# Gated feed-forward, causal attention and a second feed-forward over eight sequences

A Trainium2 kernel in raw Bass, and a series of changes to it. Each change is traced through the code, then its result is given.

The kernel is written as one instruction stream per engine, and a Python function `order()` makes a single list of stages that `run` replays on each engine that has a part in them. A prologue loads the gate and up weights in eight blocks through four `RAW` buffers, scales each row by a power of two, transposes the blocks on PE into PSUM, and lets ACT and DVE store a float16 high part and a low residual. Each gate or up product is then, per chunk of the contraction, three matmuls over such parts, accumulated in PSUM. Many buffers are views of one shared `arena`, so the same bytes serve several purposes in turn. Within the block, nothing but the counting semaphores in `s` orders the engines and the DMAs against one another: a stage raises a count when it finishes, or a later stage of its engine does so for it (as `up` does for `gate`), and its readers and the next writers of its buffers wait until that count has reached a stated value.

## The inputs

The reference program's inputs, by name, type and shape:

~~~text
L0_attn_x: float32 [8, 512, 512]
L0_attn_w_qkv: float32 [512, 1536]
L0_attn_w_out: float32 [512, 512]
L0_attn_q_gain: float32 [16]
L0_ffn_w_gate: float32 [2048, 512]
L0_ffn_w_up: float32 [2048, 512]
L0_ffn_w_down: float32 [512, 2048]
~~~

## The kernel

This version passes the check below. Parts that the changes do not touch are left out, as marked.

~~~python
import concourse.bass as bass
from concourse import mybir
from concourse.alu_op_type import AluOpType as ALU
ACT = mybir.ActivationFunctionType
AX_X = mybir.AxisListType.X
RMAX = bass.bass_isa.ReduceOp.max
F32, F16, BF16, I32 = mybir.dt.float32, mybir.dt.float16, mybir.dt.bfloat16, mybir.dt.int32
P = 128
B, S, D, H = 8, 512, 512, 16
HD = D // H
HID = 2048
KC = D // P
TT = S // P
HC = HID // P
HH = H // 2
TH = S // 2
GH = 4
ST = 3 * HD
MR = 2 * GH
VW = 2 * HD + 2
YW = 2 * HD + 1
SW = P * TT * (TT + 1) // 2
LN_EPS, QK_EPS = 1e-5, 1e-6
LEAST = 2.0 ** -60
MASKED = -1e36
EXP_BITS = 0x7F800000
LN2 = 0.6931471805599453
def build(nc, x, w_qkv, w_out, q_gain, w_gate, w_up, w_down, rope, out):
    def sb(name, cols, dt):
        return nc.alloc_sbuf_tensor(name, [P, cols], dt)
    WG = sb("WG", 2 * KC * HID, F16)[:, :].rearrange("p (s k n) -> p s k n", s=2, k=KC)
    WU = sb("WU", 2 * KC * HID, F16)[:, :].rearrange("p (s k n) -> p s k n", s=2, k=KC)
    WD = sb("WD", 2 * HC * D, F16)[:, :].rearrange("p (s k n) -> p s k n", s=2, k=HC)
    WQ = sb("WQ", 2 * KC * 3 * D, F16)[:, :].rearrange("p (s k n) -> p s k n", s=2, k=KC)
    WO = sb("WO", 2 * KC * D, F16)[:, :].rearrange("p (s k n) -> p s k n", s=2, k=KC)
# ... lines 36 to 41 left out
    arena = sb("arena", at, F32)
    def words(name, first=0, n=None):
        a, size = place[name]
        n = size - first if n is None else n
        assert first + n <= size
        return arena[:, a + first:a + first + n]
    def halves(name, first=0, n=None):
        return words(name, first, n).bitcast(F16)
    xa = words("xa").rearrange("p (t d) -> p t d", t=TT)
    xb = words("xb").rearrange("p (t d) -> p t d", t=TT)
    X = [xa, xb]
    xn = [words("xn"), words("qt", 0, D)]
    xn += [WQ.rearrange("p s k n -> p (s k n)").bitcast(F32)[:, i * D:(i + 1) * D] for i in range(2)]
    XT = [halves(n).rearrange("p (s k n) -> p s k n", s=2, k=KC) for n in ("xt", "xt2")]
    YT0, YT1 = (halves("yt", 0, 2 * S).rearrange("p (s k n) -> p s k n", s=2, k=2),
                [halves(n, 0, 2 * S).rearrange("p (s k n) -> p s k n", s=2, k=2) for n in ("xt", "xt2")])
    def YT(b, hf):
        return YT1[b % 2] if hf else YT0
    QT = halves("qt").rearrange("p (h n) -> p h n", h=HH)
    KT = halves("kt").rearrange("p (h n) -> p h n", h=HH)
    V = halves("v").rearrange("p (t h c) -> p t h c", t=TT, h=HH)
    P32 = words("work", 0, SW)
    PHI = halves("work", SW, SW // 2)
    PLO = halves("work", SW + SW // 2, SW // 2)
# ... lines 66 to 70 left out
    STK = halves("work", 5 * D, HH * ST).rearrange("p (h c) -> p h c", h=2 * HH)
    fH = [words("ffn", TH * i, TH) for i in range(2)]
    HP = [[halves("ffn", 2 * TH + TH * q + TH // 2 * i, TH // 2) for q in range(2)] for i in range(2)]
    FAR = HC - 2
    far = arena[:, place["qt"][0] + D:place["qt"][0] + D + FAR * TH].bitcast(F16).rearrange("p (j s n) -> p j s n", j=FAR, s=2)
    def H2(j):
        return [far[:, j, q] for q in range(2)] if j < FAR else HP[j % 2]
    RAW = [arena[:, 2048 * (i + 1):2048 * (i + 2)].rearrange("p (i d) -> p i d", i=4) for i in range(4)]
    wide = WQ.rearrange("p s k n -> p (s k n)").bitcast(F32), WO.rearrange("p s k n -> p (s k n)").bitcast(F32)
    WD32 = [wide[q // 3][:, q % 3 * 4 * D:(q % 3 + 1) * 4 * D].rearrange("p (k n) -> p k n", n=D) for q in range(4)]
    assert at - KC * 3 * D >= place["work"][0] and place["kt"][0] + place["kt"][1] >= place["qt"][0] + D + FAR * TH
    RAWQ = arena[:, at - KC * 3 * D:at].rearrange("p (k n) -> p k n", k=KC)
    WDflat = WD.rearrange("p s k n -> p (s k n)").bitcast(F32)
    RAWD = [WDflat[:, HID * i:HID * (i + 1)] for i in range(4)]
    RAWO = words("xb")
    ident = sb("ident", P, F32)
# ... lines 87 to 89 left out
    ropet = sb("ropet", TT * 64, F32)
    ropev = ropet[:, :].rearrange("p (t c) -> p t c", t=TT)
    gain = sb("gain", 5 * H, F32)
    hscale = sb("hscale", H, F32)
# ... lines 94 to 120 left out
    psum = nc.alloc_psum_tensor("psum", [P, 8 * 512], F32)
    def ps(b, a=0, n=512):
        return psum[:, b * 512 + a:b * 512 + a + n]
    def ps16(b):
        return psum[:, b * 512:(b + 1) * 512].bitcast(F16)
    def wd_bank(m):
        return (0, 1, 2, 6, 7)[m % 5]
    QSEG = {3: 0, 2: 512, 0: 896, 1: 1024}
    KSEG = {0: 0, 1: 512, 3: 896, 2: 1024}
    QBANKS, KBANKS = ((3,), (2, 0), (1,)), ((0,), (1, 3), (2,))
    PCOLS = (slice(0, 512), slice(512, SW))
    OUT_BANK = (2, 0, 1, 2)
    names = """c_in raw0 half0 raw1 raw2 raw3 down_in qkv_in out_in c_made wscaled wsent w_tr w_hi w_lo
        dn_tr dn_st gmax_in gmax_all scales wd_hi wd_lo sel_done pro_hi pro_lo dve_pro pool_pro
        x_in0 x_in1 stored0 stored1 x1_done x2_done out_ready var_ready rstd_ready xn_done xt_ps xt_hi xt_lo
        qk_ps v_ps qs_done sq_done vhi_done vlo_done ssq_ready r_ready qn_done rope_done
        st_hi st_lo qt_ps kt_ps qt_ev kt_ev s1_ps smax_done mst_done mt_ps mt_copied mrow_done
        s2_ps exp_done cut_done phi_done plo_done pv_ps y_read ynorm_done yt_ps yt_hi yt_lo op_ps
        gu_ps tanh_done a_done gated h_hi h_lo down_done dve_chain pool_chain"""
    s = {n: nc.alloc_semaphore(n) for n in names.split()}
    STEPS = 2 * HC
    PARK = nc.dram_tensor("park", (2, TH, D), F32, kind="Internal").ap()
    EARLY, LATER = (2, 0, 1), (B - 3, 1, 0)
    HALVES = [(0, 0, 0), (0, 0, 1), EARLY, (1, 0, 0), (1, 0, 1), (0, 1, 0), (0, 1, 1), (2, 0, 0)]
# ... lines 145 to 149 left out
    def slot(b, u, th):
        return {(2, 0, 1): (1, 1), (B - 3, 2, 0): (0, 0)}.get((b, u, th), (b % 2, th))
    def x_of(b, u, t):
        p, th = slot(b, u, t // 2)
        return X[p][:, 2 * th + t % 2, :]
    def xt_of(b, u, t):
        p, th = slot(b, u, t // 2)
        return XT[p][:, :, :, th * TH + t % 2 * P:th * TH + (t % 2 + 1) * P]
# ... lines 158 to 171 left out
    def order():
# ... lines 173 to 185 left out
        def put(*stages):
            if goal["count"] is not None:
                return
            for stage in stages:
                seen[stage] = at[0]
                o.append(stage)
                held[0] = stage[0] == "values" or held[0] and stage[0] != "y out"
        def normalize(after, b, u, tiles):
            stage = {}
            for i, t in enumerate(tiles):
                for n, name in zip(PACE, ("stats", "norm", "turn", "split")):
                    stage.setdefault(3 * i + n, []).append((name, b, u, t))
            for n in range(max(stage) + 1):
                side.append((after, sorted(stage.get(n, []), key=lambda x: ("split", "turn", "norm", "stats").index(x[0]))))
        def next_side():
            _, stages = side.pop(0)
            put(*stages)
            turned[:] = [stage for stage in stages if stage[0] == "turn"]
        def beside():
            if side and at[0] >= side[0][0] and not (held[0] and "turn" in [name for name, *_ in side[0][1]]):
                next_side()
# ... lines 207 to 244 left out
        def bank3(*stages):
            while turned and goal["count"] is None:
                piece()
            put(*stages)
        def until(stage):
            while stage not in seen and goal["count"] is None:
                piece()
# ... lines 252 to 274 left out
        def maxima(b, hf, h, w):
            put(("scores max", b, hf, h))
            for bank in range(3):
                fill(w, False)
                put(("row max", b, hf, h, bank))
# ... lines 280 to 318 left out
        def out(b, w):
            put(("out part", b, 0))
            bank3(("values", b, 1, HH - 1))
            fill(w["out 0"])
            put(("y out", b, 1, HH - 1), ("y norm", b, 1, HH - 1), ("out part", b, 1))
            fill(w["out 1"])
            bank3(("y turn", b, 1, 1))
            put(("out part", b, 2))
            fill(w["out 2"])
            for t in range(TT - 1):
                put(("out", b, t), ("out residual", b, t))
            fill(w["out 3"])
            if goal["count"] is None:
                normalize(at[0], b, 2, (0, 1) if b != B - 3 else (2, 3))
            put(("out part", b, TT - 1), ("out", b, TT - 1), ("out residual", b, TT - 1))
            if b == B - 3:
                put(("store", "x2", b, 0))
                if goal["count"] is None:
                    later.append((at[0] + 3, ("load", "x", B - 1, 0)))
        def attention(b):
            w = FEW if b in SHORT else MANY
            for hf in range(2):
                projections(b, hf, w)
                heads(b, hf, w)
            out(b, w)
        put(("w scales", 0), ("w rows", 0), ("w scales", 1))
        for j in range(8):
            if j + 2 < 8:
                put(("w scales", j + 2))
            if j + 1 < 8:
                put(("w rows", j + 1))
            if j == 6:
                put(("w turn", 6, (0, 1, 2)), ("turn", 0, 0, 1), ("split", 0, 0, 1), ("w turn", 6, (3,)))
            else:
                put(("w turn", j, range(KC)))
            if j == 3:
                put(("stats", 0, 0, 0), ("stats", 0, 0, 1))
            if j == 4:
                put(("norm", 0, 0, 0), ("norm", 0, 0, 1))
            if j == 5:
                put(("turn", 0, 0, 0), ("split", 0, 0, 0))
            put(("w out", j))
        normalize(24, 0, 0, (2, 3))
        late = {n + 1: [("wd turn", n), ("wd out", n)] + [("wd max", n // 4)] * (n % 4 == 3) for n in range(HC)}
        late[3].append(("gains",))
        late[19] = [("wd scales", 0)]
        for k in range(HC):
            late[20 + k] = [("wd parts", k)]
        late.update({37 + 2 * k: [("magnitude", 0, k)] for k in range(KC)})
        late.update({45: [("magnitude", 1, 0)], 47: [("scales", 0, 0)], 50: [("weights", 1, 0)]})
        late.update({53 + 2 * g: [("pickers", g)] for g in range(GH)})
        late.update({52 + 4 * k: [("weights", 0, k)] for k in range(KC)})
        while ("split", 0, 1, 1) not in seen or at[0] < first_piece[2, 0, HC] - 12:
            piece()
# ... lines 373 to 393 left out
    LOAD, LEFT, PACE = 9, 3, (0, 2, 3, 4)
    SHORT = (0, 1, 6, 7)
    MANY = {"qk": 1.88, "qk first": 1, "ends": 3, "stack": 2, "v first": 1.25, "turned": 1, "max first": 0.4,
            "maxima": 1, "max rows": 1, "scores": 1, "exp": 1.5, "high": 1, "low": 1, "max": 1,
            "head": 1, "end": 1, "end values": 1, "out 0": 1, "out 1": 2, "out 2": 1, "out 3": 1}
    FEW = {"qk": 1, "qk first": 2, "ends": 2.4, "stack": 2, "v first": 1, "turned": 1, "max first": 0.32,
           "maxima": 1, "max rows": 1, "scores": 0.8, "exp": 1.2, "high": 0.8, "low": 0.8, "max": 0.56,
           "head": 0.56, "end": 1, "end values": 1, "out 0": 1.25, "out 1": 1.25, "out 2": 1, "out 3": 1.5}
    ORDER = order()
    norms = [stage[1:] for stage in ORDER if stage[0] == "norm"]
    place_of_norm = {norm: k for k, norm in enumerate(norms)}
    def xn_of(b, u, t):
        if (b, u) == (0, 0) and t < 2:
            return 2 + t
        return t % 2 if (b, u) in ((0, 0), (B - 1, 2)) else 0
    def tile_no(b, hf, t):
        return (2 * b + hf) * TT + t
    def head_no(b, hf, h):
        return b * H + hf * HH + h
    def group_no(b, hf, g):
        return head_no(b, hf, g * GH) // GH
    def half_done(b, f, th):
        same = [h for h in HALVES if h[1] == f]
        return ("out_ready" if f else "x1_done"), 2 * same.index((b, f, th)) + 2
    LOADS = [[("x", b, 0) for b in range(B)] + [("x2", B - 3, 0)],
             [("x", 0, 1), ("x", 2, 1), ("x", 1, 1), ("x1", 2, 1)] + [("x", b, 1) for b in range(3, B)]]
    STORES = [[("out", b, 0) for b in range(B - 3)] + [("x2", B - 3, 0), ("out", B - 2, 0), ("out", B - 3, 0), ("out", B - 1, 0)],
              [("x1", 2, 1)] + [("out", b, 1) for b in range(B)]]
    def loaded(what):
        th = 0 if what in LOADS[0] else 1
        return f"x_in{th}", 16 * (LOADS[th].index(what) + 1)
    def stored(what):
        th = 0 if what in STORES[0] else 1
        return f"stored{th}", 16 * (STORES[th].index(what) + 1)
    def run(stages):
        for stage in ORDER:
            if stage[0] in stages:
                stages[stage[0]](*stage[1:])
    with nc.Block() as block:
        @block.sync
        def _(sp):
            def half_of(batch, th):
                return batch[th * TH:(th + 1) * TH, :].rearrange("(t p) d -> p t d", p=P)
            for j in range(8):
                w = (w_gate if j < 4 else w_up)[(j % 4) * 512:(j % 4 + 1) * 512, :].rearrange("(i p) d -> p i d", p=P)
                if j >= 4:
                    sp.wait_ge(s["w_tr"], j - 3)
                if j == 0:
                    for i in (0, 2):
                        sp.dma_start(RAW[0][:, i:i + 2, :], w[:, i:i + 2, :]).then_inc(s["raw0" if i == 0 else "half0"], 16)
                else:
                    sp.dma_start(RAW[j % 4], w).then_inc(s[f"raw{j % 4}"], 16)
                if j == 3:
                    for th in range(2):
                        sp.dma_start(xa[:, 2 * th:2 * th + 2, :], half_of(x[0], th)).then_inc(s[f"x_in{th}"], 16)
                    sp.dma_start(ropev, rope.rearrange("(t p) c -> p t c", p=P)).then_inc(s["c_in"], 16)
                    sp.dma_start(gain[:, 0:H], q_gain.rearrange("(a n) -> a n", a=1).broadcast_to([P, H])).then_inc(s["c_in"], 16)
            for t in range(4):
                sp.dma_start(RAWD[t], w_down[t * P:(t + 1) * P, :]).then_inc(s["down_in"], 16)
            sp.dma_start(RAWQ, w_qkv.rearrange("(k p) n -> p k n", p=P)).then_inc(s["qkv_in"], 16)
            sp.wait_ge(s["w_tr"], 8)
            sp.dma_start(RAWO.rearrange("p (k n) -> p k n", k=KC), w_out.rearrange("(k p) n -> p k n", p=P)).then_inc(s["out_in"], 16)
            sp.wait_ge(s["pro_lo"], 1)
            sp.wait_ge(s["xn_done"], TT)
            sp.dma_start(xb[:, 0:2, :], half_of(x[1], 0)).then_inc(s["x_in0"], 16)
            sp.dma_start(xb[:, 2:4, :], half_of(x[2], 1)).then_inc(s["x_in1"], 16)
            def store(kind, b, th):
                what = kind, b, th
                if kind == "out":
                    name, k = half_done(b, 1, th)
                    sp.wait_ge(s[name], k)
                    (p, at), to = slot(b, 2, th), half_of(out[b], th)
                elif kind == "x1":
                    name, k = half_done(b, 0, th)
                    sp.wait_ge(s[name], k)
                    (p, at), to = slot(b, 0, th), PARK[0].rearrange("(t p) d -> p t d", p=P)
                else:
                    sp.wait_ge(s["x2_done"], TT * b + 2 * th + 2)
                    (p, at), to = (b % 2, th), PARK[1].rearrange("(t p) d -> p t d", p=P)
                sp.dma_start(to, X[p][:, 2 * at:2 * at + 2, :]).then_inc(s[stored(what)[0]], 16)
            def load(kind, b, th):
                what = kind, b, th
                if kind == "x1":
                    name, k = stored(what)
                    sp.wait_ge(s[name], k)
                    gone, at, of = ("out", 0, 1), (b % 2, th), PARK[0].rearrange("(t p) d -> p t d", p=P)
                elif kind == "x2":
                    name, k = stored(what)
                    sp.wait_ge(s[name], k)
                    gone, at, of = ("out", B - 2, 0), slot(b, 2, th), PARK[1].rearrange("(t p) d -> p t d", p=P)
                else:
                    gone = {(1, 1): ("x1", 2, 1), (B - 1, 0): ("x2", B - 3, 0)}.get((b, th), ("out", b - 2, th))
                    at, of = slot(b, 0, th), half_of(x[b], th)
                name, k = stored(gone)
                sp.wait_ge(s[name], k)
                p, half = at
                sp.dma_start(X[p][:, 2 * half:2 * half + 2, :], of).then_inc(s[loaded(what)[0]], 16)
            run({"store": store, "load": load})
            for th in range(2):
                sp.wait_ge(s[f"stored{th}"], 16 * len(STORES[th]))
        @block.gpsimd
        def _(pool):
            n = [0]
            def link(ins):
                n[0] += 1
                ins.then_inc(s["pool_pro"], 1)
                pool.wait_ge(s["pool_pro"], n[0])
# ... lines 501 to 512 left out
            nc.gpsimd.affine_select(out=maskq[:, :], in_=maskq[:, :], compare_op=ALU.is_ge, fill=MASKED,
                                    base=0, pattern=[[-1, P]], channel_multiplier=1).then_inc(s["c_made"], 1)
            def wait(name, k):
                pool.wait_ge(s[name], k)
            turns = [0]
            def stats(b, u, t):
                pool.wait_ge(s["var_ready"], place_of_norm[b, u, t] + 1)
                nc.gpsimd.tensor_tensor(rstd[:, t:t + 1], var2[:, t:t + 1], mhalf[:, 0:1], ALU.pow).then_inc(s["rstd_ready"], 1)
            def qkv_out(b, hf, t):
                c = slice(16 * (t % 2), 16 * (t % 2) + 16)
                pool.wait_ge(s["ssq_ready"], tile_no(b, hf, t) + 1)
                nc.gpsimd.tensor_tensor(rn[:, c], ss2[:, c], mhalf[:, :], ALU.pow).then_inc(s["r_ready"], 1)
            def rotate(b, hf, t):
                pool.wait_ge(s["qn_done"], tile_no(b, hf, t) + 1)
                ev = qn[t % 2].rearrange("p (e o c) -> p e o c", o=2, c=HD)[:, :, 0, :]
                U = ropeU.rearrange("p (e c) -> p e c", c=HD)
                W = ropeV.rearrange("p (e c) -> p e c", c=HD)
                hw = HD // 2
                def table(a, w):
                    return ropev[:, t, a:a + w].unsqueeze(1).broadcast_to([P, HH, w])
# ... lines 533 to 538 left out
            def exp(b, hf, h, m):
                k = head_no(b, hf, h)
                def zero(blocks, n):
                    return nc.gpsimd.affine_select(out=blocks, in_=blocks, compare_op=ALU.is_ge, fill=0.0, base=0,
                                                   pattern=[[0, n], [1, P]], channel_multiplier=-1)
# ... lines 544 to 547 left out
                else:
                    zero(P32[:, 0:P].unsqueeze(1), 1).then_inc(s["cut_done"], 1)
            def wd_scales(*_):
                pool.wait_ge(s["gmax_in"], 1)
                nc.gpsimd.partition_all_reduce(gall[:, 0:1], gmax[:, 0:1], P, RMAX).then_inc(s["gmax_all"], 1)
            def scales(*_):
                pool.wait_ge(s["gmax_in"], 3)
                nc.gpsimd.partition_all_reduce(gall[:, 1:3], gmax[:, 1:3], P, RMAX).then_inc(s["gmax_all"], 1)
            run({"stats": stats, "qk out": qkv_out, "unit": rotate, "exp": exp, "wd scales": wd_scales, "scales": scales})
        @block.scalar
        def _(act):
            def scale_rows(j):
                act.wait_ge(s["wsent"], j + 2 if j else 1)
                for i in range(4):
                    if j == 0 and i == 2:
                        act.wait_ge(s["wsent"], 2)
                    c, r = 4 * j + i, RAW[j % 4][:, i, :]
                    ins = nc.scalar.activation(r, r, ACT.Copy, scale=wscale[:, c:c + 1])
                ins.then_inc(s["wscaled"], 1)
            def w_out(j):
                act.wait_ge(s["w_tr"], j + 1)
                W = WG if j < 4 else WU
                for k in range(KC):
                    nc.scalar.activation(W[:, 0, k, (j % 4) * 512:(j % 4 + 1) * 512], ps((j % 2) * 4 + k), ACT.Copy).then_inc(s["w_hi"], 1)
            def wait(name, k):
                act.wait_ge(s[name], k)
            def wd_out(m):
                act.wait_ge(s["dn_tr"], m + 1)
                q, t = m // 4, m % 4
                nc.scalar.activation(WD32[q][:, :, t * P:(t + 1) * P], ps(wd_bank(m)).rearrange("p (k n) -> p k n", n=P), ACT.Copy).then_inc(s["dn_st"], 1)
            def wd_parts(k):
                act.wait_ge(s["scales"], 1)
                nc.scalar.activation(WD[:, 0, k, :], WD32[k // 4][:, k % 4, :], ACT.Copy, scale=pgs[:, k:k + 1]).then_inc(s["wd_hi"], 1)
            def pickers(g):
                if g == 0:
                    act.wait_ge(s["down_done"], FAR)
                ones = halves("v", 0, S)[ST:ST + MR, :].rearrange("p (a n) -> p a n", a=2)
                nc.scalar.activation(KT[ST:ST + MR, g::GH, :], ones, ACT.Copy, scale=pick[ST:ST + MR, g:g + 1]).then_inc(s["sel_done"], 1)
            def split(b, u, t):
                act.wait_ge(s["xt_ps"], place_of_norm[b, u, t] + 1)
                th = t // 2
# ... lines 589 to 608 left out
            def v_out(b, hf, t):
                act.wait_ge(s["v_ps"], tile_no(b, hf, t) + 1)
                nc.scalar.activation(V[:, t, :, HD:2 * HD], ps(1, 0, 256).rearrange("p (h c) -> p h c", c=HD),
                                     ACT.Copy, scale=2.0 ** -17).then_inc(s["vhi_done"], 1)
# ... lines 613 to 621 left out
            def stack_out(b, hf, t):
                act.wait_ge(s["qt_ps"], tile_no(b, hf, t) + 1)
                nc.scalar.activation(QT[0:ST, :, t * P:(t + 1) * P], ps16(2)[0:ST, :].rearrange("p (h n) -> p h n", h=HH),
                                     ACT.Copy).then_inc(s["qt_ev"], 1)
            def max_rows(b, hf, g):
                act.wait_ge(s["mt_ps"], group_no(b, hf, g) + 1)
                nc.scalar.activation(QT[ST:ST + MR, g * GH, :], ps16(3)[ST:ST + MR, 0:S], ACT.Copy).then_inc(s["mt_copied"], 1)
# ... lines 629 to 640 left out
            def y_turn(b, hf, g):
                act.wait_ge(s["yt_ps"], group_no(b, hf, g) + 1)
                nc.scalar.activation(YT(b, hf)[:, 0, g, :], ps(3), ACT.Copy).then_inc(s["yt_hi"], 1)
            def gated(j):
# ... lines 645 to 648 left out
                nc.scalar.activation(fH[j % 2], ps(4 + j % 2, 0, TH), ACT.Tanh, scale=tscale[:, c:c + 1]).then_inc(s["tanh_done"], 1)
            def parts(j):
                act.wait_ge(s["gated"], j + 1)
                if j >= HC:
                    act.wait_ge(s["down_done"], j - 1)
                nc.scalar.activation(H2(j)[0], fH[j % 2], ACT.Copy).then_inc(s["h_hi"], 1)
            def weights(out_, k):
                if out_:
                    act.wait_ge(s["scales"], 2)
                    nc.scalar.activation(WO[:, 0], RAWO.rearrange("p (k n) -> p k n", k=KC), ACT.Copy, scale=gscale[:, 2:3]).then_inc(s["pro_hi"], 1)
                else:
                    act.wait_ge(s["pro_lo"], 1)
                    nc.scalar.activation(WQ[:, 0, k], RAWQ[:, k], ACT.Copy, scale=gscale[:, 1:2]).then_inc(s["pro_hi"], 1)
            run({"pickers": pickers, "w rows": scale_rows, "w out": w_out, "wd out": wd_out, "wd parts": wd_parts, "split": split, "qk out": qk_out, "v out": v_out, "stack": stack, "stack out": stack_out, "max rows": max_rows,
                 "weights": weights, "exp": exp, "exp high": exp_high, "y turn": y_turn, "gated": gated, "parts": parts})
        @block.vector
        def _(dve):
            V_ = nc.vector
            n = [0]
            def link(ins):
                n[0] += 1
                ins.then_inc(s["dve_pro"], 1)
                dve.wait_ge(s["dve_pro"], n[0])
            def power_of_two(out, in_):
                link(V_.tensor_scalar(out, in_, LEAST, None, ALU.max))
                link(V_.tensor_scalar(out.bitcast(I32), out.bitcast(I32), EXP_BITS, None, ALU.bitwise_and))
            link(V_.memset(lnbias[:, :], 14 * LN2))
            def w_scales(j):
                for i in range(0, 4, 2 if j == 0 else 4):
                    if j:
                        c, rows = slice(4 * j, 4 * j + 4), RAW[j % 4]
                        dve.wait_ge(s[f"raw{j % 4}"], 16 * (j // 4 + 1))
                    else:
                        c, rows = slice(i, i + 2), RAW[0][:, i:i + 2, :]
                        dve.wait_ge(s["half0" if i else "raw0"], 16)
                    link(V_.tensor_reduce(wmax[:, c], rows, AX_X, ALU.max, apply_absolute_value=True))
                    link(V_.tensor_scalar(wpow[:, c], wmax[:, c], LEAST, 2.0 ** -13, ALU.max, ALU.mult))
                    link(V_.tensor_scalar(wpow[:, c].bitcast(I32), wpow[:, c].bitcast(I32), EXP_BITS, None, ALU.bitwise_and))
                    V_.reciprocal(wscale[:, c], wpow[:, c]).then_inc(s["wsent"], 1)
                if j == 7:
                    link(V_.tensor_scalar(tscale[:, :], wpow[:, 0:HC], 2.0 ** -10, None, ALU.mult))
                    link(V_.scalar_tensor_tensor(out=pgu[:, :], in0=wpow[:, 0:HC], scalar=2.0 ** 31, in1=wpow[:, HC:2 * HC], op0=ALU.mult, op1=ALU.mult))
            def w_out(j):
                W = WG if j < 4 else WU
                for k in range(KC):
                    dve.wait_ge(s["w_hi"], 4 * j + k + 1)
                    c = slice((j % 4) * 512, (j % 4 + 1) * 512)
                    V_.tensor_tensor(W[:, 1, k, c], ps((j % 2) * 4 + k), W[:, 0, k, c], ALU.subtract).then_inc(s["w_lo"], 1)
            def gains(*_):
                dve.wait_ge(s["c_in"], 32)
                g0, g1, g2, g3, g4 = (gain[:, i * H:(i + 1) * H] for i in range(5))
                link(V_.tensor_scalar(g1.bitcast(I32), g0.bitcast(I32), 0x7FFFFFFF, None, ALU.bitwise_and))
# ... lines 701 to 706 left out
            def wait(name, k):
                dve.wait_ge(s[name], k)
            def chained(ins):
                links[0] += 1
                ins.then_inc(s["dve_chain"], 1)
                dve.wait_ge(s["dve_chain"], links[0])
# ... lines 713 to 719 left out
                    dve.wait_ge(s["x1_done"], half_done(b, 0, th)[1] - 1 + t % 2)
                else:
                    wait(*loaded(("x", b, th)))
                chained(V_.bn_stats(stat[:, 6 * t:6 * t + 6], x_of(b, u, t)))
                chained(V_.bn_aggr(mv[:, 2 * t:2 * t + 2], stat[:, 6 * t:6 * t + 6]))
                V_.tensor_scalar(var2[:, t:t + 1], mv[:, 2 * t + 1:2 * t + 2], LN_EPS, 2.0 ** -18, ALU.add, ALU.mult).then_inc(s["var_ready"], 1)
            xn_reader = [None] * 4
            def norm(b, u, t):
                k, i = place_of_norm[b, u, t], xn_of(b, u, t)
                dve.wait_ge(s["rstd_ready"], k + 1)
                if xn_reader[i]:
                    wait(*xn_reader[i])
                xn_reader[i] = "xt_ps", k + 1
                V_.tensor_scalar(xn[i], x_of(b, u, t), mv[:, 2 * t:2 * t + 1], rstd[:, t:t + 1], ALU.subtract, ALU.mult).then_inc(s["xn_done"], 1)
            def split(b, u, t):
                dve.wait_ge(s["xt_hi"], place_of_norm[b, u, t] + 1)
                xt = xt_of(b, u, t)
                V_.tensor_tensor(xt[:, 1], ps(3).rearrange("p (k n) -> p k n", k=KC), xt[:, 0], ALU.subtract).then_inc(s["xt_lo"], 1)
            def gated(j):
# ... lines 739 to 742 left out
                V_.scalar_tensor_tensor(out=fH[j % 2], in0=fH[j % 2], scalar=2.0 ** -50, in1=u, op0=ALU.mult, op1=ALU.mult).then_inc(s["gated"], 1)
            def parts(j):
                dve.wait_ge(s["h_hi"], j + 1)
                V_.tensor_tensor(H2(j)[1], fH[j % 2], H2(j)[0], ALU.subtract).then_inc(s["h_lo"], 1)
# ... lines 747 to 753 left out
            def qk_out(b, hf, t):
                c = slice(16 * (t % 2), 16 * (t % 2) + 16)
                dve.wait_ge(s["sq_done"], tile_no(b, hf, t) + 1)
                chained(V_.tensor_reduce(ss[:, c], qn[t % 2].rearrange("p (h c) -> p h c", c=HD), AX_X, ALU.add))
                V_.tensor_scalar(ss2[:, c], ss[:, c], QK_EPS, 2.0 ** -24, ALU.add, ALU.mult).then_inc(s["ssq_ready"], 1)
            def v_out(b, hf, t):
                dve.wait_ge(s["vhi_done"], tile_no(b, hf, t) + 1)
                V_.scalar_tensor_tensor(out=V[:, t, :, 0:HD], in0=ps(1, 0, 256).rearrange("p (h c) -> p h c", c=HD), scalar=2.0 ** -17,
                                        in1=V[:, t, :, HD:2 * HD], op0=ALU.mult, op1=ALU.subtract).then_inc(s["vlo_done"], 1)
            def unit(b, hf, t):
# ... lines 764 to 767 left out
                V_.tensor_tensor(qn[b2].rearrange("p (h c) -> p h c", c=HD), qs[b2].rearrange("p (h c) -> p h c", c=HD),
                                 rn[:, 16 * b2:16 * b2 + 16].unsqueeze(2).broadcast_to([P, 2 * HH, HD]), ALU.mult).then_inc(s["qn_done"], 1)
            def stack(b, hf, t):
                dve.wait_ge(s["st_hi"], tile_no(b, hf, t) + 1)
                q3 = qn[t % 2].rearrange("p (h c) -> p h c", c=HD)
                V_.tensor_tensor(STK[:, 0:HH, 2 * HD:ST], q3[:, 0:HH, :], STK[:, 0:HH, 0:HD], ALU.subtract)
                V_.tensor_tensor(STK[:, HH:2 * HH, HD:2 * HD], q3[:, HH:2 * HH, :], STK[:, HH:2 * HH, 0:HD], ALU.subtract).then_inc(s["st_lo"], 1)
            def stack_out(b, hf, t):
                dve.wait_ge(s["kt_ps"], tile_no(b, hf, t) + 1)
                V_.tensor_copy(KT[0:ST, :, t * P:(t + 1) * P], ps16(3)[0:ST, :].rearrange("p (h n) -> p h n", h=HH)).then_inc(s["kt_ev"], 1)
# ... lines 778 to 792 left out
            def max_rows(b, hf, g):
                dve.wait_ge(s["mt_copied"], group_no(b, hf, g) + 1)
                V_.tensor_copy(QT[ST:ST + MR, g * GH + 1:(g + 1) * GH, :],
                               QT[ST:ST + MR, g * GH, :].unsqueeze(1).broadcast_to([MR, GH - 1, S])).then_inc(s["mrow_done"], 1)
            def exp_low(b, hf, h, m):
                k, c = head_no(b, hf, h), PCOLS[m]
# ... lines 799 to 813 left out
            def y_norm(b, hf, h):
                dve.wait_ge(s["y_read"], head_no(b, hf, h) + 1)
                yv, rec = Yf[:, :, h % GH, :], yrec[:, h % GH * TT:(h % GH + 1) * TT]
                V_.tensor_tensor(yv, yv, rec.unsqueeze(2).broadcast_to([P, TT, HD]), ALU.mult).then_inc(s["ynorm_done"], 1)
            def y_turn(b, hf, g):
                dve.wait_ge(s["yt_hi"], group_no(b, hf, g) + 1)
                V_.tensor_tensor(YT(b, hf)[:, 1, g, :], ps(3), YT(b, hf)[:, 0, g, :], ALU.subtract).then_inc(s["yt_lo"], 1)
            def out_residual(b, t):
                dve.wait_ge(s["op_ps"], TT * b + t + 1)
                x_t = X[b % 2][:, t, :]
                V_.scalar_tensor_tensor(out=x_t, in0=ps(OUT_BANK[t]), scalar=unscale[:, 2:3], in1=x_t, op0=ALU.mult, op1=ALU.add).then_inc(s["x2_done"], 1)
            def wd_max(q):
                dve.wait_ge(s["dn_st"], 4 * q + 4)
                pro_link(V_.tensor_reduce(dmax[:, 4 * q:4 * q + 4], WD32[q], AX_X, ALU.max, apply_absolute_value=True))
                if q == 3:
                    pro_link(V_.tensor_tensor(pgs[:, :], dmax[:, :], pgu[:, :], ALU.mult))
                    V_.tensor_reduce(gmax[:, 0:1], pgs[:, :], AX_X, ALU.max).then_inc(s["gmax_in"], 1)
            def wd_scales(*_):
                dve.wait_ge(s["gmax_all"], 1)
                power_of_two(gpow[:, 0:1], gall[:, 0:1])
                pro_link(V_.reciprocal(grec[:, 0:1], gpow[:, 0:1]))
                pro_link(V_.tensor_scalar(unscale[:, 0:1], gpow[:, 0:1], 2.0 ** -14, None, ALU.mult))
                pro_link(V_.tensor_scalar(gscale[:, 0:1], grec[:, 0:1], 2.0 ** 13, None, ALU.mult))
                V_.tensor_scalar(pgs[:, :], pgu[:, :], gscale[:, 0:1], None, ALU.mult).then_inc(s["scales"], 1)
                dve.wait_ge(s["scales"], 1)
            def wd_parts(k):
                dve.wait_ge(s["wd_hi"], k + 1)
                V_.scalar_tensor_tensor(out=WD[:, 1, k, :], in0=WD32[k // 4][:, k % 4, :], scalar=pgs[:, k:k + 1], in1=WD[:, 0, k, :], op0=ALU.mult, op1=ALU.subtract).then_inc(s["wd_lo"], 1)
            def magnitude(out_, k):
                wait("out_in" if out_ else "qkv_in", 16)
                if out_:
                    pro_link(V_.tensor_reduce(gmax[:, 2:3], RAWO, AX_X, ALU.max, apply_absolute_value=True))
                else:
                    pro_link(V_.tensor_reduce(qmax[:, k:k + 1], RAWQ[:, k], AX_X, ALU.max, apply_absolute_value=True))
            def scales(*_):
                V_.tensor_reduce(gmax[:, 1:2], qmax[:, :], AX_X, ALU.max).then_inc(s["gmax_in"], 2)
                dve.wait_ge(s["gmax_all"], 2)
                power_of_two(gpow[:, 1:3], gall[:, 1:3])
                pro_link(V_.reciprocal(grec[:, 1:3], gpow[:, 1:3]))
                pro_link(V_.tensor_scalar(unscale[:, 1:2], gpow[:, 1:2], 2.0 ** -22, None, ALU.mult))
                pro_link(V_.scalar_tensor_tensor(out=unscale[:, 2:3], in0=gpow[:, 1:2], scalar=2.0 ** -18, in1=gpow[:, 2:3], op0=ALU.mult, op1=ALU.mult))
                V_.tensor_scalar(gscale[:, 1:3], grec[:, 1:3], 2.0 ** 13, None, ALU.mult).then_inc(s["scales"], 1)
                dve.wait_ge(s["scales"], 2)
            def weights(out_, k):
                dve.wait_ge(s["pro_hi"], 1 if out_ else k + 2)
                W, raw, c = ((WO, RAWO, 2) if out_ else (WQ[:, :, k:k + 1], RAWQ[:, k], 1))
                V_.scalar_tensor_tensor(out=W[:, 1].rearrange("p k n -> p (k n)"), in0=raw, scalar=gscale[:, c:c + 1],
                                        in1=W[:, 0].rearrange("p k n -> p (k n)"), op0=ALU.mult, op1=ALU.subtract).then_inc(s["pro_lo"], 1)
            run({"gains": gains, "w scales": w_scales, "w out": w_out, "wd max": wd_max, "wd scales": wd_scales, "wd parts": wd_parts, "magnitude": magnitude, "scales": scales, "weights": weights,
                 "stats": stats, "norm": norm, "split": split, "gated": gated, "parts": parts, "residual": residual,
                 "qk out": qk_out, "v out": v_out, "unit": unit, "stack": stack, "stack out": stack_out, "row max": row_max,
                 "maxima": maxima, "max rows copy": max_rows, "exp low": exp_low, "y norm": y_norm, "y out": y_out, "y turn": y_turn, "out residual": out_residual})
        @block.tensor
        def _(pe):
            T_ = nc.tensor
            def three(o, lhs, rhs, first, last):
                T_.matmul(o, lhs(0), rhs(0), start=first, stop=False)
                T_.matmul(o, lhs(0), rhs(1), start=False, stop=False)
                return T_.matmul(o, lhs(1), rhs(0), start=False, stop=last)
            pe.wait_ge(s["c_made"], 1)
            def wait(name, k):
                pe.wait_ge(s[name], k)
            reader = {2: None, 3: ("w_lo", 20)}
            scored = [None]
            def take(bank, *last):
                if reader[bank]:
                    wait(*reader[bank])
                reader[bank] = last
            def turn(b, u, t):
                k, bank = place_of_norm[b, u, t], 3
                pe.wait_ge(s["xn_done"], k + 1)
                take(bank, "xt_lo", k + 1)
                for kc in range(KC):
                    ins = T_.transpose(ps(bank, kc * P, P), xn[xn_of(b, u, t)][:, kc * P:(kc + 1) * P], ident[:, :])
                ins.then_inc(s["xt_ps"], 1)
            def w_turn(j, chunks):
                pe.wait_ge(s["wscaled"], j + 1)
                if j >= 2:
                    pe.wait_ge(s["w_lo"], 4 * (j - 1))
                for k in chunks:
                    if (j, k) == (6, 3):
                        take(3, "w_lo", 28)
                    for i in range(4):
                        ins = T_.transpose(ps((j % 2) * 4 + k, i * P, P), RAW[j % 4][:, i, k * P:(k + 1) * P], ident[:, :])
                if KC - 1 in chunks:
                    ins.then_inc(s["w_tr"], 1)
            def wd_turn(m):
                q, t = m // 4, m % 4
                if m == 0:
                    pe.wait_ge(s["down_in"], 64)
                    pe.wait_ge(s["w_lo"], 32)
                if m >= 5:
                    pe.wait_ge(s["dn_st"], m - 4)
                for i in range(4):
                    ins = T_.transpose(ps(wd_bank(m), i * P, P), RAWD[t][:, (4 * q + i) * P:(4 * q + i + 1) * P], ident[:, :])
                ins.then_inc(s["dn_tr"], 1)
            def half_product(j, W, at):
                b, f, i = steps[j]
                c = i % HC
                p, th = slot(b, 2 * f, i // HC)
                for kc in range(KC):
                    ins = three(ps(4 + j % 2, at, TH), lambda q: W[:, q, kc, c * P:(c + 1) * P],
                                lambda q: XT[p][:, q, kc, th * TH:(th + 1) * TH], kc == 0, kc == KC - 1)
                return ins
            def gate(j):
                b, f, i = steps[j]
                if j >= 2:
                    pe.wait_ge(s["gated"], j - 1)
                if j in (0, 1, 12):
                    pe.wait_ge(s["w_lo"], 29 + j if j < 2 else 32)
                if i % HC == 0:
                    pe.wait_ge(s["xt_lo"], place_of_norm[b, 2 * f, 2 * (i // HC) + 1] + 1)
                half_product(j, WG, 0)
            def up(j):
                half_product(j, WU, TH).then_inc(s["gu_ps"], 1)
            def down(j):
                c = steps[j][2] % HC
                pe.wait_ge(s["h_lo"], j + 1)
                if j < HC:
                    pe.wait_ge(s["wd_lo"], j + 1)
                if j and c == 0:
                    b, f, i = steps[j - 1]
                    wait(*half_done(b, f, i // HC))
# ... lines 937 to 975 left out
            def bank_free(bank):
                if scored[0]:
                    name, k = scored[0]
                    wait(name, 3 * k + bank + 1 if name == "smax_done" else 2 * k + min(bank, 1) + 1)
# ... lines 980 to 1023 left out
            def y_turn(b, hf, g):
# ... lines 1025 to 1029 left out
                ins.then_inc(s["yt_ps"], 1)
            def out_chunks(b, t, chunks):
                for kc in chunks:
                    ins = three(ps(OUT_BANK[t]), lambda q: YT(b, kc // 2)[:, q, kc % 2, t * P:(t + 1) * P], lambda q: WO[:, q, kc, :], kc == 0, kc == KC - 1)
                return ins
# ... lines 1035 to 1041 left out
            def out_product(b, t):
                pe.wait_ge(s["yt_lo"], group_no(b + 1, 0, 0))
                out_chunks(b, t, [KC - 1]).then_inc(s["op_ps"], 1)
                if t == 3:
                    reader[2] = "x2_done", TT * b + 4
# ... lines 1047 to 1049 left out
_INS = ["L0_attn_x", "L0_attn_w_qkv", "L0_attn_w_out", "L0_attn_q_gain", "L0_ffn_w_gate", "L0_ffn_w_up", "L0_ffn_w_down"]
# ... lines 1051 to 1057 left out
def kernel(**inputs):
# ... lines 1059 to 1063 left out
    for name in _INS:
        a = np.ascontiguousarray(inputs[name])
        arrays[f"in_{name}"] = a
        args.append(nc.dram_tensor(f"in_{name}", a.shape, F32, kind="ExternalInput").ap())
    arrays["rope_table"] = rope_table()
    args.append(nc.dram_tensor("rope_table", (S, 64), F32, kind="ExternalInput").ap())
    args.append(nc.dram_tensor("out", (B, S, D), F32, kind="ExternalOutput").ap())
# ... lines 1071 to 1074 left out
~~~

## The check

Each version is built for the chip and then run in the instruction-level simulator with its race detector on. The run must end, and the outputs must be finite and agree with the reference within bounds. A version can fail by a data race (a PSUM bank conflict among them), a semaphore race, a deadlock, NaN or inf, wrong values, a read of memory that it has not written, or a refusal by the build. The simulator fills memory that was never written with NaN and refuses most reads of bytes that still belong to an earlier tile.

## Change 1, to the kernel above

~~~diff
--- before.py
+++ after.py
@@ -51,7 +51,6 @@
     xb = words("xb").rearrange("p (t d) -> p t d", t=TT)
     X = [xa, xb]
     xn = [words("xn"), words("qt", 0, D)]
-    xn += [WQ.rearrange("p s k n -> p (s k n)").bitcast(F32)[:, i * D:(i + 1) * D] for i in range(2)]
     XT = [halves(n).rearrange("p (s k n) -> p s k n", s=2, k=KC) for n in ("xt", "xt2")]
     YT0, YT1 = (halves("yt", 0, 2 * S).rearrange("p (s k n) -> p s k n", s=2, k=2),
                 [halves(n, 0, 2 * S).rearrange("p (s k n) -> p s k n", s=2, k=2) for n in ("xt", "xt2")])
@@ -130,7 +129,7 @@
     QBANKS, KBANKS = ((3,), (2, 0), (1,)), ((0,), (1, 3), (2,))
     PCOLS = (slice(0, 512), slice(512, SW))
     OUT_BANK = (2, 0, 1, 2)
-    names = """c_in raw0 half0 raw1 raw2 raw3 down_in qkv_in out_in c_made wscaled wsent w_tr w_hi w_lo
+    names = """c_in raw0 raw1 raw2 raw3 down_in qkv_in out_in c_made wscaled wsent w_tr w_hi w_lo
         dn_tr dn_st gmax_in gmax_all scales wd_hi wd_lo sel_done pro_hi pro_lo dve_pro pool_pro
         x_in0 x_in1 stored0 stored1 x1_done x2_done out_ready var_ready rstd_ready xn_done xt_ps xt_hi xt_lo
         qk_ps v_ps qs_done sq_done vhi_done vlo_done ssq_ready r_ready qn_done rope_done
@@ -343,20 +342,19 @@
             out(b, w)
         put(("w scales", 0), ("w rows", 0), ("w scales", 1))
         for j in range(8):
+            if j == 6:
+                put(("split", 0, 0, 0))
             if j + 2 < 8:
                 put(("w scales", j + 2))
             if j + 1 < 8:
                 put(("w rows", j + 1))
-            if j == 6:
-                put(("w turn", 6, (0, 1, 2)), ("turn", 0, 0, 1), ("split", 0, 0, 1), ("w turn", 6, (3,)))
-            else:
-                put(("w turn", j, range(KC)))
-            if j == 3:
+            put(("w turn", j))
+            if j == 4:
                 put(("stats", 0, 0, 0), ("stats", 0, 0, 1))
-            if j == 4:
-                put(("norm", 0, 0, 0), ("norm", 0, 0, 1))
             if j == 5:
-                put(("turn", 0, 0, 0), ("split", 0, 0, 0))
+                put(("norm", 0, 0, 0), ("turn", 0, 0, 0), ("norm", 0, 0, 1))
+            if j == 7:
+                put(("turn", 0, 0, 1), ("split", 0, 0, 1))
             put(("w out", j))
         normalize(24, 0, 0, (2, 3))
         late = {n + 1: [("wd turn", n), ("wd out", n)] + [("wd max", n // 4)] * (n % 4 == 3) for n in range(HC)}
@@ -403,8 +401,6 @@
     norms = [stage[1:] for stage in ORDER if stage[0] == "norm"]
     place_of_norm = {norm: k for k, norm in enumerate(norms)}
     def xn_of(b, u, t):
-        if (b, u) == (0, 0) and t < 2:
-            return 2 + t
         return t % 2 if (b, u) in ((0, 0), (B - 1, 2)) else 0
     def tile_no(b, hf, t):
         return (2 * b + hf) * TT + t
@@ -440,7 +436,7 @@
                     sp.wait_ge(s["w_tr"], j - 3)
                 if j == 0:
                     for i in (0, 2):
-                        sp.dma_start(RAW[0][:, i:i + 2, :], w[:, i:i + 2, :]).then_inc(s["raw0" if i == 0 else "half0"], 16)
+                        sp.dma_start(RAW[0][:, i:i + 2, :], w[:, i:i + 2, :]).then_inc(s["raw0"], 16)
                 else:
                     sp.dma_start(RAW[j % 4], w).then_inc(s[f"raw{j % 4}"], 16)
                 if j == 3:
@@ -677,10 +673,10 @@
                 for i in range(0, 4, 2 if j == 0 else 4):
                     if j:
                         c, rows = slice(4 * j, 4 * j + 4), RAW[j % 4]
-                        dve.wait_ge(s[f"raw{j % 4}"], 16 * (j // 4 + 1))
+                        dve.wait_ge(s[f"raw{j % 4}"], 48 if j == 4 else 16 * (j // 4 + 1))
                     else:
                         c, rows = slice(i, i + 2), RAW[0][:, i:i + 2, :]
-                        dve.wait_ge(s["half0" if i else "raw0"], 16)
+                        dve.wait_ge(s["raw0"], 8 * i + 16)
                     link(V_.tensor_reduce(wmax[:, c], rows, AX_X, ALU.max, apply_absolute_value=True))
                     link(V_.tensor_scalar(wpow[:, c], wmax[:, c], LEAST, 2.0 ** -13, ALU.max, ALU.mult))
                     link(V_.tensor_scalar(wpow[:, c].bitcast(I32), wpow[:, c].bitcast(I32), EXP_BITS, None, ALU.bitwise_and))
@@ -723,10 +719,12 @@
                 chained(V_.bn_stats(stat[:, 6 * t:6 * t + 6], x_of(b, u, t)))
                 chained(V_.bn_aggr(mv[:, 2 * t:2 * t + 2], stat[:, 6 * t:6 * t + 6]))
                 V_.tensor_scalar(var2[:, t:t + 1], mv[:, 2 * t + 1:2 * t + 2], LN_EPS, 2.0 ** -18, ALU.add, ALU.mult).then_inc(s["var_ready"], 1)
-            xn_reader = [None] * 4
+            xn_reader = [None, None]
             def norm(b, u, t):
                 k, i = place_of_norm[b, u, t], xn_of(b, u, t)
                 dve.wait_ge(s["rstd_ready"], k + 1)
+                if (b, u, t) == (0, 0, 0):
+                    dve.wait_ge(s["w_tr"], 6)
                 if xn_reader[i]:
                     wait(*xn_reader[i])
                 xn_reader[i] = "xt_ps", k + 1
@@ -886,17 +884,16 @@
                 for kc in range(KC):
                     ins = T_.transpose(ps(bank, kc * P, P), xn[xn_of(b, u, t)][:, kc * P:(kc + 1) * P], ident[:, :])
                 ins.then_inc(s["xt_ps"], 1)
-            def w_turn(j, chunks):
+            def w_turn(j):
                 pe.wait_ge(s["wscaled"], j + 1)
                 if j >= 2:
                     pe.wait_ge(s["w_lo"], 4 * (j - 1))
-                for k in chunks:
-                    if (j, k) == (6, 3):
+                for k in range(KC):
+                    if j == 6 and k == 3:
                         take(3, "w_lo", 28)
                     for i in range(4):
                         ins = T_.transpose(ps((j % 2) * 4 + k, i * P, P), RAW[j % 4][:, i, k * P:(k + 1) * P], ident[:, :])
-                if KC - 1 in chunks:
-                    ins.then_inc(s["w_tr"], 1)
+                ins.then_inc(s["w_tr"], 1)
             def wd_turn(m):
                 q, t = m // 4, m % 4
                 if m == 0:
~~~

The change drops the two WQ-backed xn buffers, reorders the first two tiles' normalization stages with a w_tr wait in norm, and counts both halves of the first weight load on raw0. Two things are to be checked: whether raw0 at 16 guarantees that RAW[0][:, 0:2, :] has landed, and whether w_tr at 6 covers every read of RAW bytes that xn[0] and xn[1] overwrite.

For j = 0 the SP block issues two loads back to back, `RAW[0][:, 0:2, :]` and `RAW[0][:, 2:4, :]`, and both increment `raw0` by 16. Each spans 128 partitions. According to the DMA page of the Trainium skill, such a load runs on 16 engines, and each engine posts its own +1 when its share has landed. Two loads in flight therefore mix 32 single increments on one semaphore.

In `w_scales(0)` the pass i = 0 runs `dve.wait_ge(s["raw0"], 8 * i + 16)`, which asks for 16 of those 32. Early engines of the second load can supply part of the 16 while a slower engine still owes rows of the first. The wait can then pass and `tensor_reduce` reads rows that have not arrived. The counts 32 and 48 equal everything issued by then and are safe.

`w_turn` raises `w_tr` once per call. `RAW[0]` is read by turns 0 and 4, `RAW[1]` by turns 1 and 5, so a count of 6 closes both blocks before either `norm` write; where `xn` and `qt` lie in `arena` is set in lines left out. The version breaks earlier, as a semaphore race on `raw0`.

Verdict: it fails with a semaphore race.

Result: the version failed with a semaphore race.

~~~text
SemaphoreRace: DVE (I-7420) waits for semaphore $101 raw0 >= 16, which can be met by SP (I-52) (incremented it to 16) and also by SP (I-53) (incremented it to 32): on hardware the wait may pass after either.
~~~

## Change 2, to the kernel above

This one passes the check and is taken as given; later changes start from it.

~~~diff
--- before.py
+++ after.py
@@ -51,7 +51,6 @@
     xb = words("xb").rearrange("p (t d) -> p t d", t=TT)
     X = [xa, xb]
     xn = [words("xn"), words("qt", 0, D)]
-    xn += [WQ.rearrange("p s k n -> p (s k n)").bitcast(F32)[:, i * D:(i + 1) * D] for i in range(2)]
     XT = [halves(n).rearrange("p (s k n) -> p s k n", s=2, k=KC) for n in ("xt", "xt2")]
     YT0, YT1 = (halves("yt", 0, 2 * S).rearrange("p (s k n) -> p s k n", s=2, k=2),
                 [halves(n, 0, 2 * S).rearrange("p (s k n) -> p s k n", s=2, k=2) for n in ("xt", "xt2")])
@@ -77,6 +76,7 @@
         return [far[:, j, q] for q in range(2)] if j < FAR else HP[j % 2]
     RAW = [arena[:, 2048 * (i + 1):2048 * (i + 2)].rearrange("p (i d) -> p i d", i=4) for i in range(4)]
     wide = WQ.rearrange("p s k n -> p (s k n)").bitcast(F32), WO.rearrange("p s k n -> p (s k n)").bitcast(F32)
+    FOLD = [wide[0][:, 1024 * i:1024 * (i + 1)].rearrange("p (i n) -> p i n", i=4) for i in range(2)]
     WD32 = [wide[q // 3][:, q % 3 * 4 * D:(q % 3 + 1) * 4 * D].rearrange("p (k n) -> p k n", n=D) for q in range(4)]
     assert at - KC * 3 * D >= place["work"][0] and place["kt"][0] + place["kt"][1] >= place["qt"][0] + D + FAR * TH
     RAWQ = arena[:, at - KC * 3 * D:at].rearrange("p (k n) -> p k n", k=KC)
@@ -343,20 +343,19 @@
             out(b, w)
         put(("w scales", 0), ("w rows", 0), ("w scales", 1))
         for j in range(8):
+            if j == 6:
+                put(("split", 0, 0, 0))
             if j + 2 < 8:
                 put(("w scales", j + 2))
             if j + 1 < 8:
                 put(("w rows", j + 1))
-            if j == 6:
-                put(("w turn", 6, (0, 1, 2)), ("turn", 0, 0, 1), ("split", 0, 0, 1), ("w turn", 6, (3,)))
-            else:
-                put(("w turn", j, range(KC)))
-            if j == 3:
+            put(("w turn", j))
+            if j == 4:
                 put(("stats", 0, 0, 0), ("stats", 0, 0, 1))
-            if j == 4:
-                put(("norm", 0, 0, 0), ("norm", 0, 0, 1))
             if j == 5:
-                put(("turn", 0, 0, 0), ("split", 0, 0, 0))
+                put(("norm", 0, 0, 0), ("turn", 0, 0, 0), ("norm", 0, 0, 1))
+            if j == 7:
+                put(("turn", 0, 0, 1), ("split", 0, 0, 1))
             put(("w out", j))
         normalize(24, 0, 0, (2, 3))
         late = {n + 1: [("wd turn", n), ("wd out", n)] + [("wd max", n // 4)] * (n % 4 == 3) for n in range(HC)}
@@ -403,8 +402,6 @@
     norms = [stage[1:] for stage in ORDER if stage[0] == "norm"]
     place_of_norm = {norm: k for k, norm in enumerate(norms)}
     def xn_of(b, u, t):
-        if (b, u) == (0, 0) and t < 2:
-            return 2 + t
         return t % 2 if (b, u) in ((0, 0), (B - 1, 2)) else 0
     def tile_no(b, hf, t):
         return (2 * b + hf) * TT + t
@@ -723,10 +720,12 @@
                 chained(V_.bn_stats(stat[:, 6 * t:6 * t + 6], x_of(b, u, t)))
                 chained(V_.bn_aggr(mv[:, 2 * t:2 * t + 2], stat[:, 6 * t:6 * t + 6]))
                 V_.tensor_scalar(var2[:, t:t + 1], mv[:, 2 * t + 1:2 * t + 2], LN_EPS, 2.0 ** -18, ALU.add, ALU.mult).then_inc(s["var_ready"], 1)
-            xn_reader = [None] * 4
+            xn_reader = [None, None]
             def norm(b, u, t):
                 k, i = place_of_norm[b, u, t], xn_of(b, u, t)
                 dve.wait_ge(s["rstd_ready"], k + 1)
+                if (b, u, t) == (0, 0, 0):
+                    dve.wait_ge(s["w_tr"], 6)
                 if xn_reader[i]:
                     wait(*xn_reader[i])
                 xn_reader[i] = "xt_ps", k + 1
@@ -886,17 +885,16 @@
                 for kc in range(KC):
                     ins = T_.transpose(ps(bank, kc * P, P), xn[xn_of(b, u, t)][:, kc * P:(kc + 1) * P], ident[:, :])
                 ins.then_inc(s["xt_ps"], 1)
-            def w_turn(j, chunks):
+            def w_turn(j):
                 pe.wait_ge(s["wscaled"], j + 1)
                 if j >= 2:
                     pe.wait_ge(s["w_lo"], 4 * (j - 1))
-                for k in chunks:
-                    if (j, k) == (6, 3):
+                for k in range(KC):
+                    if j == 6 and k == 3:
                         take(3, "w_lo", 28)
                     for i in range(4):
                         ins = T_.transpose(ps((j % 2) * 4 + k, i * P, P), RAW[j % 4][:, i, k * P:(k + 1) * P], ident[:, :])
-                if KC - 1 in chunks:
-                    ins.then_inc(s["w_tr"], 1)
+                ins.then_inc(s["w_tr"], 1)
             def wd_turn(m):
                 q, t = m // 4, m % 4
                 if m == 0:
~~~

## Change 3, on top of change 2

~~~diff
--- before.py
+++ after.py
@@ -76,7 +76,6 @@
         return [far[:, j, q] for q in range(2)] if j < FAR else HP[j % 2]
     RAW = [arena[:, 2048 * (i + 1):2048 * (i + 2)].rearrange("p (i d) -> p i d", i=4) for i in range(4)]
     wide = WQ.rearrange("p s k n -> p (s k n)").bitcast(F32), WO.rearrange("p s k n -> p (s k n)").bitcast(F32)
-    FOLD = [wide[0][:, 1024 * i:1024 * (i + 1)].rearrange("p (i n) -> p i n", i=4) for i in range(2)]
     WD32 = [wide[q // 3][:, q % 3 * 4 * D:(q % 3 + 1) * 4 * D].rearrange("p (k n) -> p k n", n=D) for q in range(4)]
     assert at - KC * 3 * D >= place["work"][0] and place["kt"][0] + place["kt"][1] >= place["qt"][0] + D + FAR * TH
     RAWQ = arena[:, at - KC * 3 * D:at].rearrange("p (k n) -> p k n", k=KC)
@@ -890,8 +889,6 @@
                 if j >= 2:
                     pe.wait_ge(s["w_lo"], 4 * (j - 1))
                 for k in range(KC):
-                    if j == 6 and k == 3:
-                        take(3, "w_lo", 28)
                     for i in range(4):
                         ins = T_.transpose(ps((j % 2) * 4 + k, i * P, P), RAW[j % 4][:, i, k * P:(k + 1) * P], ident[:, :])
                 ins.then_inc(s["w_tr"], 1)
@@ -917,8 +914,6 @@
                 b, f, i = steps[j]
                 if j >= 2:
                     pe.wait_ge(s["gated"], j - 1)
-                if j in (0, 1, 12):
-                    pe.wait_ge(s["w_lo"], 29 + j if j < 2 else 32)
                 if i % HC == 0:
                     pe.wait_ge(s["xt_lo"], place_of_norm[b, 2 * f, 2 * (i // HC) + 1] + 1)
                 half_product(j, WG, 0)
~~~

The change removes the FOLD views, the take of bank 3 in w_turn, and the w_lo waits in gate. Two things are to be checked: whether w_turn(6) writes PSUM bank 3 only after split(0, 0, 0) has read it on both engines, and whether gate writes banks 4 and 5 only after w_out(7) has read them.

In the version it starts from, `turn(0, 0, 0)` is put at j == 5, ahead of `w turn` 6. PE fills `ps(3)` and raises `xt_ps` to 1; ACT's `split` waits for that, and DVE's `split` reads `ps(3)` after `xt_hi`. `w_turn(6)` writes `ps((j % 2) * 4 + k, i * P, P)`, so its k = 3 chunk lands in bank 3 too.

Without the `take`, `w_turn(6)` waits only for `wscaled` at 7 and `w_lo` at 20. ACT's `scale_rows(6)` gives the first, ahead of ACT's `split(0, 0, 0)`; DVE's `w_out(4)` gives the second. Neither count depends on `split`, so PE may overwrite bank 3 while ACT reads it. The PSUM page of the Trainium skill calls this a collision, with corrupted reads.

`w_out(7)` reads banks 4 and 5 and raises `w_lo` to 29 and 30. For the first step of the half (0, 0, 0), `gate` now waits only for `xt_lo` at 2, raised by `split(0, 0, 1)`, which DVE runs before `w_out(7)`. That wait leaves a second gap, later in PE's order than `w_turn(6)`, so bank 3 breaks first.

Verdict: it fails with a data race.

Result: the version failed with a data race.

~~~text
PsumBankConflict: PSUM bank conflict (core 0): Activation READ(psum) and the earlier PE WRITE(psum) both use PSUM bank 3, partitions 0-31, and nothing orders them: the earlier instruction is PE instruction #116 and engine Activation is only synchronized with PE instructions through #100. Two engines may not access one 2048-byte PSUM bank within the same 32-partition quadrant at the same time, reads included and whether or not their bytes overlap (here partitions 0-127 on PE and 0-127 on Activation): the bank is one single-ported RAM per partition and the hardware does not arbitrate. On trn2 the NEFF runs to completion and NRT reports TRAINIUM_NC_ERROR_TYPE_PSUM_COLLISION (NRT_EXEC_COMPLETED_WITH_ERR, code 1004), a colliding read can return corrupted data and a colliding Activation or DVE write is mostly dropped; measured for every pairing of a PE write, an Activation read or write and a DVE read or write in one block, clean across quadrants and across banks. Order the two with a semaphore wait, or put them on different banks. (neuron-cc's scheduler fences such pairs, in a pass concourse does not run; Tile serializes the accesses to each PSUM bank.)
[cut]
~~~

## Change 4, on top of change 2

~~~diff
--- before.py
+++ after.py
@@ -76,7 +76,6 @@
         return [far[:, j, q] for q in range(2)] if j < FAR else HP[j % 2]
     RAW = [arena[:, 2048 * (i + 1):2048 * (i + 2)].rearrange("p (i d) -> p i d", i=4) for i in range(4)]
     wide = WQ.rearrange("p s k n -> p (s k n)").bitcast(F32), WO.rearrange("p s k n -> p (s k n)").bitcast(F32)
-    FOLD = [wide[0][:, 1024 * i:1024 * (i + 1)].rearrange("p (i n) -> p i n", i=4) for i in range(2)]
     WD32 = [wide[q // 3][:, q % 3 * 4 * D:(q % 3 + 1) * 4 * D].rearrange("p (k n) -> p k n", n=D) for q in range(4)]
     assert at - KC * 3 * D >= place["work"][0] and place["kt"][0] + place["kt"][1] >= place["qt"][0] + D + FAR * TH
     RAWQ = arena[:, at - KC * 3 * D:at].rearrange("p (k n) -> p k n", k=KC)
@@ -431,20 +430,16 @@
         def _(sp):
             def half_of(batch, th):
                 return batch[th * TH:(th + 1) * TH, :].rearrange("(t p) d -> p t d", p=P)
+            sp.dma_start(ropev, rope.rearrange("(t p) c -> p t c", p=P)).then_inc(s["c_in"], 16)
+            sp.dma_start(gain[:, 0:H], q_gain.rearrange("(a n) -> a n", a=1).broadcast_to([P, H])).then_inc(s["c_in"], 16)
             for j in range(8):
-                w = (w_gate if j < 4 else w_up)[(j % 4) * 512:(j % 4 + 1) * 512, :].rearrange("(i p) d -> p i d", p=P)
+                w = (w_gate if j < 4 else w_up)[(j % 4) * 512:(j % 4 + 1) * 512, :]
                 if j >= 4:
                     sp.wait_ge(s["w_tr"], j - 3)
-                if j == 0:
-                    for i in (0, 2):
-                        sp.dma_start(RAW[0][:, i:i + 2, :], w[:, i:i + 2, :]).then_inc(s["raw0" if i == 0 else "half0"], 16)
-                else:
-                    sp.dma_start(RAW[j % 4], w).then_inc(s[f"raw{j % 4}"], 16)
-                if j == 3:
-                    for th in range(2):
-                        sp.dma_start(xa[:, 2 * th:2 * th + 2, :], half_of(x[0], th)).then_inc(s[f"x_in{th}"], 16)
-                    sp.dma_start(ropev, rope.rearrange("(t p) c -> p t c", p=P)).then_inc(s["c_in"], 16)
-                    sp.dma_start(gain[:, 0:H], q_gain.rearrange("(a n) -> a n", a=1).broadcast_to([P, H])).then_inc(s["c_in"], 16)
+                sp.dma_start(RAW[j % 4], w.rearrange("(i p) d -> p i d", p=P)).then_inc(s[f"raw{j % 4}"], 16)
+                if j in (4, 5):
+                    th = j - 4
+                    sp.dma_start(xa[:, 2 * th:2 * th + 2, :], half_of(x[0], th)).then_inc(s[f"x_in{th}"], 16)
             for t in range(4):
                 sp.dma_start(RAWD[t], w_down[t * P:(t + 1) * P, :]).then_inc(s["down_in"], 16)
             sp.dma_start(RAWQ, w_qkv.rearrange("(k p) n -> p k n", p=P)).then_inc(s["qkv_in"], 16)
@@ -554,10 +549,8 @@
         @block.scalar
         def _(act):
             def scale_rows(j):
-                act.wait_ge(s["wsent"], j + 2 if j else 1)
+                act.wait_ge(s["wsent"], j + 1)
                 for i in range(4):
-                    if j == 0 and i == 2:
-                        act.wait_ge(s["wsent"], 2)
                     c, r = 4 * j + i, RAW[j % 4][:, i, :]
                     ins = nc.scalar.activation(r, r, ACT.Copy, scale=wscale[:, c:c + 1])
                 ins.then_inc(s["wscaled"], 1)
~~~

The change removes FOLD, issues the rope and gain loads first, loads RAW[0] in one DMA on raw0, moves the xa loads later, and lowers the wsent count in scale_rows. Two things are to be checked: whether wsent at j + 1 guarantees that the wscale columns of block j are written, and whether the counts w_scales(0) awaits on raw0 and half0 are reached.

`w_scales(0)` runs its loop twice, for i = 0 and 2, because the step is 2 when j == 0. Each pass ends in a `reciprocal` that writes two columns of `wscale` and raises `wsent` by 1. Every later block raises it once, so block j is complete at j + 2. `scale_rows(0)` now waits for `wsent` at 1, which the pass i = 0 meets after writing `wscale[:, 0:2]`. ACT then runs its four activations with no further wait. The one for i = 2 takes `scale=wscale[:, c:c + 1]` with c = 2, a column that nothing has written.

The single load of `RAW[0]` adds 16 to `raw0`, so the first wait in `w_scales(0)` passes. The second is unchanged: `dve.wait_ge(s["half0" if i else "raw0"], 16)` asks for 16 on `half0`, and the diff removes the `dma_start` that raised it. DVE stops there, with `wsent` at 1 and `wscale[:, 2:4]` unwritten.

That second fault would end in a deadlock, but DVE's stop does not hold ACT. ACT is still free to run and reads the unwritten column of `wscale` first.

Verdict: it reads memory that it has not written, or goes out of bounds.

Result: the version read memory that it had not written, or went out of bounds.

~~~text
RuntimeError: Attempt to read data for sbuf tensor wscale (id: 21) accessed memory that's uninitialized
~~~
